# A change to a kernel

A Trainium2 kernel in raw Bass. Each change is traced through the code before it is run; then its result is given, and at the end why.

## The inputs

The reference program's inputs, by name, type and shape:

~~~text
x: float32 [4, 512, 256]
ctx_1024: float32 [4, 512, 256]
L0_xattn_Wq: float32 [256, 256]
L0_xattn_bq: float32 [256]
L0_xattn_Wk: float32 [256, 256]
L0_xattn_bk: float32 [256]
L0_xattn_Wv: float32 [256, 256]
L0_xattn_bv: float32 [256]
L0_xattn_Wo: float32 [256, 256]
L0_xattn_bo: float32 [256]
L0_ffn_w1: float32 [1024, 256]
L0_ffn_b1: float32 [1024]
L0_ffn_w2: float32 [256, 1024]
L0_ffn_b2: float32 [256]
~~~

## The kernel

This version passes the check below. Parts that the changes do not touch are left out, as marked.

~~~python
from contextlib import ExitStack
import numpy as np
import concourse.bass as bass
import concourse.mybir as mybir
F32 = mybir.dt.float32
BF16 = mybir.dt.bfloat16
I16 = mybir.dt.int16
I32 = mybir.dt.int32
ALU = mybir.AluOpType
ACT = mybir.ActivationFunctionType
AX = mybir.AxisListType
P = 128
NB, L, D = 4, 512, 256
H, DK = 16, 16
FF = 1024
NA = L // P
NC = D // P
NK = FF // P
TOPK = 6
NG = 2
GR = NB // NG * H
RE_E, IM_E, RE_O, IM_O = range(4)
NPART = 6
EPS = 1e-5
ABSENT = -3.0e38
SLOT = {0: 0, 3: 1, 2: 2, 1: 3}
def dft_constants():
    theta = 2.0 * np.pi / L
    t = np.arange(P)
    m = np.arange(P // 2)
    even = np.concatenate([4 * m, 4 * m + 2])
    odd = 4 * np.arange(P) + 1
    def cos(f, n):
        return np.cos(theta * (np.multiply.outer(f, n) % L))
    def sin(f, n):
        return np.sin(theta * (np.multiply.outer(f, n) % L))
# ... lines 37 to 43 left out
    def im_even(n):
        rows = -c_even * sin(even, n)
        rows[0] = np.cos(np.pi * n) / L
        return rows
    sign = np.where(np.arange(P) < 64, 1.0, -1.0)[:, None]
    to_signal = np.stack([np.concatenate([c_even * cos(even, t), sign * c_even * cos(even, t)], axis=1),
                       np.concatenate([im_even(t), sign * im_even(t)], axis=1),
                       np.concatenate([c * cos(odd, t), c * sin(odd, t)], axis=1),
                       np.concatenate([-c * sin(odd, t), c * cos(odd, t)], axis=1)], axis=1)
    k = np.arange(NPART)
    parts = np.stack([-np.isin(k, (1, 2, 4)).astype(float), -(k == 2).astype(float)], axis=1)
    return [np.ascontiguousarray(a, dtype=np.float32) for a in (forward, to_signal, np.eye(P), parts)]
def build(nc, x, ctx, wq_t, wkv_t, wo_t, bq, bkv, bo, w1_t, b1, w2_t, b2, c_forward, c_signal, c_eye, c_parts, out):
    es = ExitStack()
    with es:
        def sb(name, shape, dt=F32):
            return es.enter_context(nc.sbuf_tensor(name, shape, dt))
        def sem(name):
            return es.enter_context(nc.semaphore(name))
# ... lines 63 to 71 left out
        w1f = sb("w1f", [P, NC * FF])
        w2f = sb("w2f", [P, NC * FF])
        bq_row = sb("bq_row", [1, D])
        bkv_row = sb("bkv_row", [1, 2 * D])
        bkv_dc = sb("bkv_dc", [1, 2 * D])
        bo_all = sb("bo_all", [P, D])
        b1_all = sb("b1_all", [NPART, FF])
        b2_all = sb("b2_all", [P, D])
        res = sb("res", [P, NB, NA, D])
        ctx_in = sb("ctx_in", [P, 2, NA, D])
        stats = sb("stats", [P, NA, 6])
        mv = sb("mv", [P, NA, 2])
        rstd = sb("rstd", [P, NA])
        xn = sb("xn", [P, NA, D])
# ... lines 86 to 93 left out
        kv_f = sb("kv_f", [P, NB, 4, 2 * D])
# ... lines 95 to 130 left out
        xraw = sb("xraw", [P, NA])
        xround = sb("xround", [P, NA, D], I16)
        xdeq = sb("xdeq", [P, NB, NA])
        xq = sb("xq", [P, NA, D], BF16)
        xq_t = sb("xq_t", [P, NB, NA, NC, P], BF16)
        hid = [w[:, k * FF:(k + 1) * FF] for w in (w1f, w2f) for k in range(2)]
        b1_part = sb("b1_part", [NPART, FF], BF16)
        b1_rows = sb("b1_rows", [NPART, FF], BF16)
        parts = sb("parts", [NPART, 2])
        aug = sb("aug", [P, NA, NPART], BF16)
        aug_t = sb("aug_t", [NPART, NB, NA, P], BF16)
        winv = sb("winv", [P, 1])
        s_part = sb("s_part", [P, NA])
        s_full = sb("s_full", [P, NA])
        hsquare = x_f[:].rearrange("p c n -> p (c n)")
# ... lines 146 to 156 left out
        wsum = sb("wsum", [P, 2])
        wtot = sb("wtot", [P, 2])
# ... lines 159 to 169 left out
        psum = es.enter_context(nc.psum_tensor("psum", [P, 8, L], F32))
        def bank(i):
            return psum[:, i, :]
        K_BANKS, Q_BANKS, A_BANKS = 0, 4, 6
        I_BANKS, O_BANKS, X_BANKS = 6, 2, 4
        M_BANKS = (A_BANKS, 0)
        G_BANKS = (3, 1)
        H_BANKS, Y_BANKS, T_BANKS = 0, 4, 6
        def tile(m, j, back):
            return m - (back - j + NA - 1) // NA, (j - back) % NA, m * NA + (j - back)
        ROUNDED, TURNED, COPIED, SUMMED, FINISHED = 2, 3, 4, 5, 6
        def needed(count):
            return not isinstance(count, int) or count > 0
        def t_bank(i):
            return bank(T_BANKS + i).bitcast(BF16)
        def x_bank(i):
            return bank(X_BANKS + i).bitcast(BF16)
        def rows(g):
            return slice(g * GR, (g + 1) * GR)
        s = {}
        for name in ("c_fwd_in", "wq_in", "wkv_in", "bias_in", "late_in", "b1_in", "b1_step", "b1_made", "s_full_made", "s_hi_made", "s_part_made", "s_mid_made", "aug_made", "w1_in", "w2_in", "x_in0", "x_in1", "x_in2", "x_in3", "c_in0", "c_in1", "c_in2", "c_in3",
                     "consts", "zeros_made", "stats_made", "mv_made", "rstd_t", "rstd_made", "xn_made", "x_sum_made", "xs_made",
                     "c_sum_made", "cs_made", "spec_done", "spec_copied", "q_done", "kv_done", "kv_copied",
                     "bkv_made", "kv_biased", "q_biased", "prod_made", "prod_used", "res_made",
                     "wabs_made", "wtot_made", "wmean_made", "wdeq_made", "wscale_made", "w_step", "w_quantised",
                     "cross_made", "corr_done", "corr_even_copied", "corr_made", "max_made", "neg_made", "sent_made",
                     "rest_made", "exp_made", "mask_made", "gsum_made", "grec_made", "g_made", "g_t_done", "g_t_copied",
                     "g_sum_made", "gs_made", "g_f_done", "g_f_copied", "g_ready",
                     "m_ab", "out_re_made", "m_cd", "out_im_made", "at_done", "pm_copied", "at_used",
                     "stats2_made", "mv2_made", "xc_made", "xmax_made", "xv_made", "xve_made", "xr_made", "xraw_made", "xm_made", "xinv_made", "xscale_made", "xround", "xq_made", "b2_added",
# ... lines 200 to 206 left out
        def by_heads(ap):
            return ap.rearrange("p f (h d) -> p f h d", d=DK)
        block = es.enter_context(nc.Block())
        @block.sync
        def _(sp):
            sp.dma_start(ctx_in[:, 0], ctx_v[:, 0]).then_inc(s["c_in0"], 16)
            sp.dma_start(forward[:], c_forward).then_inc(s["c_fwd_in"], 16)
            sp.dma_start(res[:, 0], x_v[:, 0]).then_inc(s["x_in0"], 16)
            sp.dma_start(wkv[:], wkv_t.rearrange("(c p) n -> p c n", p=P)).then_inc(s["wkv_in"], 16)
            sp.dma_start(wq[:], wq_t.rearrange("(c p) n -> p c n", p=P)).then_inc(s["wq_in"], 16)
            sp.dma_start(bq_row[:], bq.unsqueeze(0)).then_inc(s["bias_in"], 16)
            sp.dma_start(bkv_row[:], bkv.unsqueeze(0)).then_inc(s["bias_in"], 16)
            sp.dma_start(bo_all[:], bo.partition_broadcast(P)).then_inc(s["bias_in"], 16)
            sp.dma_start(b1_all[:], b1.partition_broadcast(NPART)).then_inc(s["b1_in"], 16)
            sp.dma_start(parts[:], c_parts).then_inc(s["b1_in"], 16)
            sp.dma_start(res[:, 1], x_v[:, 1]).then_inc(s["x_in1"], 16)
            sp.dma_start(ctx_in[:, 1], ctx_v[:, 1]).then_inc(s["c_in1"], 16)
            sp.dma_start(res[:, 2], x_v[:, 2]).then_inc(s["x_in2"], 16)
            sp.dma_start(w1f[:].rearrange("p (c n) -> p c n", c=NC), w1_t.rearrange("(c p) n -> p c n", p=P)).then_inc(s["w1_in"], 16)
            sp.dma_start(w2f[:].rearrange("p (c n) -> p c n", c=NK), w2_t.rearrange("(c p) n -> p c n", p=P)).then_inc(s["w2_in"], 16)
            sp.dma_start(res[:, 3], x_v[:, 3]).then_inc(s["x_in3"], 16)
            sp.dma_start(eye[:], c_eye).then_inc(s["late_in"], 16)
            sp.dma_start(to_signal[:], c_signal).then_inc(s["late_in"], 16)
            sp.dma_start(wo[:], wo_t.rearrange("(c p) n -> p c n", p=P)).then_inc(s["late_in"], 16)
            sp.dma_start(b2_all[:], b2.partition_broadcast(P)).then_inc(s["late_in"], 16)
            for n in (2, 3):
                sp.wait_ge(s["cs_made"], n - 1)
                sp.dma_start(ctx_in[:, n % 2], ctx_v[:, n]).then_inc(s[f"c_in{n}"], 16)
            with sp.Fori(0, NB) as m:
                for j in range(NA):
                    sp.wait_ge(s["y_made"], m * NA + (j + 1))
                    sp.dma_start(out_v[:, m, j], res[:, m, j]).then_inc(s["stored"], 16)
            sp.wait_ge(s["stored"], 16 * NA * NB)
        LATE = 4 * 16
        @block.tensor
        def _(pe):
            def spectrum(dst, even, odd, c, done):
                cols = slice(c * P, (c + 1) * P)
                parts = dst.rearrange("q (k f) -> q k f", k=4)
                pe.matmul(parts[:, 0:2, 0:64], even[:, 0, cols], forward[:, 0:128].rearrange("p (k f) -> p k f", k=2),
                          start=True, stop=False)
                pe.matmul(parts[:, 0:2, 64:128], even[:, 1, cols], forward[:, 128:256].rearrange("p (k f) -> p k f", k=2),
                          start=False, stop=False)
                pe.matmul(dst[:, 256:512], odd[:, 0, cols], forward[:, 256:512], start=False, stop=False)
                pe.matmul(dst[:, 256:512], odd[:, 1, cols], forward[:, 512:768], start=False, stop=True).then_inc(done, 1)
            def keep_busy(b, count):
                for _ in range(count):
                    pe.matmul(bank(b), zeros[:, 0:P], zeros[:], start=True, stop=True)
            pe.wait_ge(s["zeros_made"], 1)
            keep_busy(K_BANKS, 12)
            pe.wait_ge(s["c_fwd_in"], 16)
            def transform(n, before_kv=None, after_kv=None, after_q=None):
                for k in range(2):
                    even, odd, made = ((c_even, c_odd, s["cs_made"]), (x_even, x_odd, s["xs_made"]))[k]
# ... lines 261 to 318 left out
            def turn_g(g):
                pe.wait_ge(s["g_made"], g + 1)
                if g == 0:
                    pe.wait_ge(s["kv_copied"], 4 * (NB - 1))
                for a in range(NA):
                    mm = pe.transpose(psum[:, G_BANKS[g], a * GR:(a + 1) * GR], chosen[:, a * P:(a + 1) * P], eye[0:GR, 0:GR])
                mm.then_inc(s["g_t_done"], 1)
# ... lines 326 to 353 left out
            def project(n, half):
                if half == 0:
                    pe.wait_ge(s["at_used"], n * 4 + 2)
                for k in range(2):
                    a = 2 * half + k
                    for c in range(NC):
                        mm = pe.matmul(psum[:, O_BANKS + half, k * D:(k + 1) * D], out_t[:, c, SLOT[a], :], wo[:, c, :],
                                       start=(c == 0), stop=(c == NC - 1))
                mm.then_inc(s["at_done"], 1)
# ... lines 363 to 385 left out
            project(1, 1)
            pe.wait_ge(s["consts"], 3)
            for n in (2, 3):
                inverse(n, 0)
# ... lines 390 to 407 left out
            def turn_h(m, j):
                m, j, t = tile(m, j, TURNED)
                pe.wait_ge(s["hq_made"], t + 1)
                if needed(t - 1):
                    pe.wait_ge(s["ht_copied"], t - 1)
                for k in range(NK):
                    mm = pe.transpose(t_bank(j % 2)[:, k * P:(k + 1) * P], hq[:, j % 2, k * P:(k + 1) * P], eye16[:])
                mm.then_inc(s["ht_done"], 1)
            def down(m, j):
                m, j, t = tile(m, j, SUMMED)
                pe.wait_ge(s["ht_copied"], t + 1)
                if needed(t - 1):
                    pe.wait_ge(s["y_made"], t - 1)
                for k in range(NK):
                    mm = pe.matmul(psum[:, Y_BANKS + j % 2, 0:D], hq_t[:, j % 2, k, :], w2q[:, k, :],
                                   start=(k == 0), stop=(k == NK - 1))
                mm.then_inc(s["y_done"], 1)
            pe.wait_ge(s["w_quantised"], 2)
            pe.wait_ge(s["b1_made"], 1)
            for m in (0, 1):
                for j in range(NA):
                    if (m, j) == (0, 1):
                        pe.wait_ge(s["at_used"], 4 * NB)
                    up(m, j)
                    if (m, j) == (0, 2):
# ... lines 433 to 453 left out
        @block.scalar
        def _(act):
            def copy_spectra(n, k):
                for c in range(NC):
                    act.wait_ge(s["spec_done"], n * 4 + (2 * k + c + 1))
                    act.copy((c_f, x_f)[k][:, c, :], bank(A_BANKS + c)).then_inc(s["spec_copied"], 1)
            def copy_kv(n, ft):
                act.wait_ge(s["kv_done"], n * 4 + (ft + 1))
                act.copy(kv_f[:, n, ft, :], bank(K_BANKS + ft)).then_inc(s["kv_copied"], 1)
            def exponents(g):
                act.wait_ge(s["neg_made"], g + 1)
                act.wait_ge(s["corr_made"], g + 1)
                act.activation(expd[:], corr[:, 0:L], ACT.Exp, bias=neg_top[:, 0:1], scale=1.0 / DK).then_inc(s["exp_made"], 1)
            def copy_corr_even(g):
                act.wait_ge(s["corr_done"], g * 2 + 1)
                act.copy(corr_even[:], psum[0:GR, M_BANKS[g] + 1, 0:2 * P]).then_inc(s["corr_even_copied"], 1)
            def copy_g(g):
                act.wait_ge(s["g_t_done"], g + 1)
                act.copy(g_t[:, :, rows(g)], psum[:, G_BANKS[g], 0:NA * GR].rearrange("p (a n) -> p a n", a=NA)).then_inc(s["g_t_copied"], 1)
            act.wait_ge(s["consts"], 1)
            act.activation(warm[:], half_neg[:, 0:1], ACT.Exp)
            for n in range(NB):
                copy_spectra(n, 0)
                if n:
                    copy_spectra(n, 1)
                if n == 3:
                    copy_g(0)
                for ft in range(4):
                    if (n, ft) == (2, 2):
                        copy_corr_even(0)
                    copy_kv(n, ft)
                if n == 0:
                    copy_spectra(n, 1)
                if n == 2:
                    exponents(0)
            def inverse_copy(n, c):
                act.wait_ge(s["at_done"], n * 4 + (c + 1))
                act.copy(pm[:, c], psum[:, I_BANKS + c, 0:2 * P]).then_inc(s["pm_copied"], 1)
            def centre(n):
                act.wait_ge(s["mv2_made"], n + 1)
                if n:
                    act.wait_ge(s["xround"], n)
                for a in range(NA):
                    ins = act.activation(xc[:, a, :], res[:, n, a, :], ACT.Identity, bias=mv[:, a, 0:1], scale=-1.0)
                ins.then_inc(s["xc_made"], 1)
            def copy_x(n):
                act.wait_ge(s["xt_done"], n + 1)
                act.copy(aug_t[:, n].rearrange("k a r -> k (a r)").bitcast(I32), x_bank(1)[0:NPART, 0:NA * P].bitcast(I32)).then_inc(s["xt_copied"], 1)
                act.copy(xq_t[:, n].rearrange("p a c r -> p (a c r)").bitcast(I32), x_bank(0).bitcast(I32)).then_inc(s["xt_copied"], 1)
            inverse_copy(0, 0)
# ... lines 504 to 519 left out
            def gelu(m, j):
                _, _, t = tile(m, j, 0)
                act.wait_ge(s["h_done"], t + 1)
                if needed(t - 3):
                    act.wait_ge(s["hq_made"], t - 3)
                hb = psum[:, H_BANKS + 2 * (j % 2):H_BANKS + 2 * (j % 2) + 2, :].rearrange("p k n -> p (k n)")
                act.activation(hid[j], hb, ACT.Gelu, scale=xdeq[:, m, j:j + 1]).then_inc(s["hid_made"], 1)
            def square(m, j):
                _, _, t = tile(m, j, 0)
                act.wait_ge(s["hid_made"], t + 1)
                act.activation(hsquare, hid[j], ACT.Square, scale=FF ** -0.5, accum_out=hss[:, j:j + 1]).then_inc(s["hss_made"], 1)
            def copy_h(m, j):
                m, j, t = tile(m, j, COPIED)
                act.wait_ge(s["ht_done"], t + 1)
                if needed(t - 1):
                    act.wait_ge(s["y_done"], t - 1)
                act.copy(hq_t[:, j % 2].rearrange("p k r -> p (k r)").bitcast(I32), t_bank(j % 2).bitcast(I32)).then_inc(s["ht_copied"], 1)
# ... lines 537 to 551 left out
                    copy_h(m, j)
                    square(m, j)
            for j in range(COPIED):
                copy_h(NB, j)
        @block.vector
        def _(dve):
            def normalise(n, between=None):
                for a in range(NA):
                    ins = dve.bn_stats(stats[:, a, :], res[:, n, a, :])
                ins.then_inc(s["stats_made"], 1)
                dve.wait_ge(s["stats_made"], n + 1)
                for a in range(NA):
                    ins = dve.bn_aggr(mv[:, a, :], stats[:, a, :])
                ins.then_inc(s["mv_made"], 1)
                if between:
                    between()
                dve.wait_ge(s["rstd_made"], n + 1)
                for a in range(NA):
                    ins = dve.tensor_scalar(xn[:, a, :], res[:, n, a, :], mv[:, a, 0:1], rstd[:, a:a + 1], ALU.subtract, ALU.mult)
                ins.then_inc(s["xn_made"], 1)
            def combine_x(n):
                dve.wait_ge(s["xn_made"], n + 1)
                dve.tensor_tensor(x_sum[:], xn[:, 0:2, :], xn[:, 2:4, :], ALU.add).then_inc(s["x_sum_made"], 1)
                if n:
                    dve.wait_ge(s["spec_done"], n * 4)
                dve.tensor_tensor(x_odd[:], xn[:, 0:2, :], xn[:, 2:4, :], ALU.subtract)
                dve.wait_ge(s["x_sum_made"], n + 1)
                dve.tensor_tensor(x_even[:, 0, :], x_sum[:, 0, :], x_sum[:, 1, :], ALU.add)
                dve.tensor_tensor(x_even[:, 1, :], x_sum[:, 0, :], x_sum[:, 1, :], ALU.subtract).then_inc(s["xs_made"], 1)
            def multiply(n):
                for fam in range(2):
                    q = psum[:, Q_BANKS + fam, :].rearrange("p (k d) -> p k d", k=2)
                    k_re, k_im = kv_f[:, n, 2 * fam, 0:D], kv_f[:, n, 2 * fam + 1, 0:D]
                    dve.wait_ge(s["q_done"], n * 2 + (fam + 1))
                    if fam == 0:
                        dve.scalar_tensor_tensor(q[0:1, 0, :], bq_row[:], float(L), q[0:1, 0, :], ALU.mult, ALU.add).then_inc(s["q_biased"], 1)
                        dve.wait_ge(s["kv_biased"], n + 1)
                        dve.wait_ge(s["q_biased"], n + 1)
                    dve.wait_ge(s["kv_copied"], n * 4 + (2 * fam + 2))
                    dve.tensor_tensor(prod[:, 0:2, :], q, kv_f[:, n, 2 * fam:2 * fam + 2, 0:D], ALU.mult)
                    dve.tensor_tensor(prod[:, 2, :], q[:, 1, :], k_re, ALU.mult)
                    dve.tensor_tensor(prod[:, 3, :], q[:, 0, :], k_im, ALU.mult).then_inc(s["prod_made"], 1)
                    dve.wait_ge(s["prod_made"], n * 2 + (fam + 1))
                    dve.tensor_reduce(prod_sum[:, fam, :, bass.ds(n * H, H)], prod[:].rearrange("p k (h d) -> p k h d", d=DK),
                                      AX.X, ALU.add).then_inc(s["prod_used"], 1)
                    dve.wait_ge(s["prod_used"], n * 2 + (fam + 1))
            dve.memset(zeros[:], 0.0).then_inc(s["zeros_made"], 1)
            dve.memset(half_neg[:], -0.5)
            dve.memset(eps[:], EPS)
            dve.memset(eps1[:], 1.0 + EPS)
            dve.memset(eps2[:], EPS * EPS)
            dve.memset(ones[:], 1.0)
            dve.memset(one_neg[:], -1.0).then_inc(s["consts"], 1)
            dve.memset(corr[:, L:L + 2], ABSENT).then_inc(s["consts"], 1)
            def sum_weights():
                for k, (w, arrived) in enumerate(((w1f, s["w1_in"]), (w2f, s["w2_in"]))):
                    dve.wait_ge(arrived, 16)
                    dve.tensor_reduce(wsum[:, k:k + 1], w[:], AX.X, ALU.add, apply_absolute_value=True).then_inc(s["wabs_made"], 1)
            def quantise_weights():
                dve.wait_ge(s["wtot_made"], 1)
                dve.tensor_scalar(wmean[:], wtot[:], 1.0 / (D * FF), 1e-5, ALU.mult, ALU.max).then_inc(s["wmean_made"], 1)
                dve.wait_ge(s["wmean_made"], 1)
                dve.tensor_scalar(wdeq[:], wmean[:], 1.0 / 127.0, None, ALU.mult).then_inc(s["wdeq_made"], 1)
                dve.wait_ge(s["wdeq_made"], 1)
                dve.reciprocal(winv[:], wdeq[:, 0:1])
                dve.reciprocal(wscale[:], wmean[:]).then_inc(s["wscale_made"], 1)
                dve.wait_ge(s["wscale_made"], 1)
                for k, (w, wq_) in enumerate(((w1f, w1q), (w2f, w2q))):
                    dve.tensor_scalar(wround, w[:], wscale[:, k:k + 1], 1.0, ALU.mult, ALU.min).then_inc(s["w_step"], 1)
                    dve.wait_ge(s["w_step"], k + 1)
                    dve.tensor_scalar(wq_[:].rearrange("p c n -> p (c n)"), wround, -1.0, None, ALU.max).then_inc(s["w_quantised"], 1)
                    dve.wait_ge(s["w_quantised"], k + 1)
            def part_b1():
                dve.wait_ge(s["b1_in"], 32)
                dve.tensor_copy(b1_part[:], b1_all[:]).then_inc(s["b1_step"], 1)
                dve.wait_ge(s["b1_step"], 1)
                dve.scalar_tensor_tensor(b1_all[:], b1_part[:], parts[:, 0:1], b1_all[:], ALU.mult, ALU.add).then_inc(s["b1_step"], 1)
            def part_b1_again():
                dve.wait_ge(s["b1_step"], 2)
                dve.tensor_copy(b1_part[:], b1_all[:]).then_inc(s["b1_step"], 1)
                dve.wait_ge(s["b1_step"], 3)
                dve.scalar_tensor_tensor(b1_rows[:], b1_part[:], parts[:, 1:2], b1_all[:], ALU.mult, ALU.add).then_inc(s["b1_made"], 1)
            def cross_spectra(g):
                r = rows(g)
                e_re, e_im = cross[:, RE_E:RE_O + 1:2, r], cross[:, IM_E:IM_O + 1:2, r]
                dve.tensor_tensor(e_re, prod_sum[:, :, 0, r], prod_sum[:, :, 1, r], ALU.add).then_inc(s["cross_made"], 1)
                dve.tensor_tensor(e_im, prod_sum[:, :, 2, r], prod_sum[:, :, 3, r], ALU.subtract).then_inc(s["cross_made"], 1)
                dve.wait_ge(s["cross_made"], g * 4 + 2)
                dve.tensor_copy(cross[0:1, RE_E, r], prod_sum[0:1, 0, 0, r]).then_inc(s["cross_made"], 1)
                dve.tensor_copy(cross[0:1, IM_E, r], prod_sum[0:1, 0, 1, r]).then_inc(s["cross_made"], 1)
            def choose(g):
                dve.wait_ge(s["corr_even_copied"], g + 1)
                dve.wait_ge(s["corr_done"], g * 2 + 2)
                even = corr_even[:].rearrange("n (a t) -> n a t", a=2)
                odd = psum[0:GR, M_BANKS[g], 0:2 * P].rearrange("n (a t) -> n a t", a=2)
                delays = corr[:, 0:L].rearrange("n (a t) -> n a t", a=NA)
                dve.tensor_tensor(delays[:, 0:4:3], even, odd, ALU.add)
                dve.tensor_tensor(delays[:, 2], even[:, 0], odd[:, 0], ALU.subtract)
                dve.tensor_tensor(delays[:, 1], even[:, 1], odd[:, 1], ALU.subtract).then_inc(s["corr_made"], 1)
                dve.wait_ge(s["corr_made"], g + 1)
                dve.max(top[:], corr[:, 0:L]).then_inc(s["max_made"], 1)
                dve.wait_ge(s["max_made"], g + 1)
                dve.tensor_scalar(neg_top[:], top[:, 0:1], -1.0 / DK, None, ALU.mult).then_inc(s["neg_made"], 1)
                dve.memset(top[:, TOPK:8], ABSENT).then_inc(s["sent_made"], 1)
                dve.wait_ge(s["sent_made"], g + 1)
                dve.match_replace(rest[:], top[:], corr[:], -1.0e38).then_inc(s["rest_made"], 1)
                dve.wait_ge(s["rest_made"], g + 1)
                dve.tensor_tensor(rest[:, 0:L], corr[:, 0:L], rest[:, 0:L], ALU.not_equal).then_inc(s["mask_made"], 1)
            def weigh(g):
                dve.wait_ge(s["mask_made"], g + 1)
                dve.wait_ge(s["exp_made"], g + 1)
                dve.tensor_tensor_reduce(out=expd[:], in0=expd[:], in1=rest[:, 0:L], scale=1.0, scalar=0.0,
                                         op0=ALU.mult, op1=ALU.add, accum_out=gsum[:]).then_inc(s["gsum_made"], 1)
                dve.wait_ge(s["gsum_made"], g + 1)
                dve.reciprocal(grec[:], gsum[:]).then_inc(s["grec_made"], 1)
                dve.wait_ge(s["grec_made"], g + 1)
                dve.tensor_scalar(chosen[:], expd[:], grec[:, 0:1], None, ALU.mult).then_inc(s["g_made"], 1)
            def combine_g(g):
                r = rows(g)
                dve.wait_ge(s["g_t_copied"], g + 1)
                dve.tensor_tensor(g_sum[:, :, r], g_t[:, 0:2, r], g_t[:, 2:4, r], ALU.add).then_inc(s["g_sum_made"], 1)
                dve.tensor_tensor(g_odd[:, :, r], g_t[:, 0:2, r], g_t[:, 2:4, r], ALU.subtract).then_inc(s["gs_made"], 1)
                dve.wait_ge(s["g_sum_made"], g + 1)
                dve.tensor_tensor(g_even[:, 0, r], g_sum[:, 0, r], g_sum[:, 1, r], ALU.add)
                dve.tensor_tensor(g_even[:, 1, r], g_sum[:, 0, r], g_sum[:, 1, r], ALU.subtract).then_inc(s["gs_made"], 1)
            def copy_g_spectrum(g):
                r = rows(g)
# ... lines 679 to 688 left out
            def g_of(g, n):
                return g[:, :, bass.ds(n * H, H)].unsqueeze(3).broadcast_to([P, 2, H, DK])
            def v_of(n, part):
                return by_heads(kv_f[:, n, part:part + 3:2, D:2 * D])
            def out_re_products(n):
                if n % (NB // NG) == 0:
                    dve.wait_ge(s["g_ready"], n // (NB // NG) * 3 + 3)
                if n:
                    dve.wait_ge(s["out_re_made"], n)
                dve.tensor_tensor(by_heads(m_a[:]), v_of(n, 0), g_of(g_re, n), ALU.mult)
                dve.tensor_tensor(by_heads(m_b[:]), v_of(n, 1), g_of(g_im, n), ALU.mult).then_inc(s["m_ab"], 1)
            def out_re(n):
                dve.wait_ge(s["m_ab"], n + 1)
                if n:
                    dve.wait_ge(s["at_done"], n * 4 - 2)
                dve.tensor_tensor(out_f[:, :, 0, :], m_a[:], m_b[:], ALU.subtract).then_inc(s["out_re_made"], 1)
            def inverse_out(n, c):
                dve.wait_ge(s["pm_copied"], n * 2 + (c + 1))
                odd = psum[:, I_BANKS + c, 2 * P:4 * P]
                dve.tensor_tensor(out_t[:, c, 0:2].rearrange("p a t -> p (a t)"), pm[:, c], odd, ALU.add)
                dve.tensor_tensor(out_t[:, c, 2:4].rearrange("p a t -> p (a t)"), pm[:, c], odd, ALU.subtract).then_inc(s["at_used"], 1)
            def add_residual(n, half):
                dve.wait_ge(s["at_done"], n * 4 + (3 + half))
                if half == 0:
                    dve.wait_ge(s["res_made"], n + 1)
                x1 = res[:, n, 2 * half:2 * half + 2, :].rearrange("p a d -> p (a d)")
                dve.tensor_tensor(x1, x1, bank(O_BANKS + half), ALU.add).then_inc(s["at_used"], 1)
            def stats2(n):
                dve.wait_ge(s["at_used"], n * 4 + 4)
                for a in range(NA):
                    ins = dve.bn_stats(stats[:, a, :], res[:, n, a, :])
                ins.then_inc(s["stats2_made"], 1)
            def mean_var2(n):
                dve.wait_ge(s["stats2_made"], n + 1)
                if n:
                    dve.wait_ge(s["xv_made"], n)
                for a in range(NA):
                    ins = dve.bn_aggr(mv[:, a, :], stats[:, a, :])
                ins.then_inc(s["mv2_made"], 1)
            def row_max(n):
                dve.wait_ge(s["xc_made"], n + 1)
                dve.tensor_reduce(xmax[:], xc[:], AX.X, ALU.max, apply_absolute_value=True).then_inc(s["xmax_made"], 1)
            def x_raw(n):
                dve.wait_ge(s["xmax_made"], n + 1)
                dve.wait_ge(s["xr_made"], n + 1)
                dve.tensor_tensor(xraw[:], xmax[:], xr[:], ALU.mult).then_inc(s["xraw_made"], 1)
            def x_clip(n):
                dve.wait_ge(s["xraw_made"], n + 1)
                dve.tensor_scalar(xm[:], xraw[:], 1e-5, None, ALU.max).then_inc(s["xm_made"], 1)
            def x_inverse(n):
                dve.wait_ge(s["xm_made"], n + 1)
                if n:
                    dve.wait_ge(s["s_full_made"], n)
                dve.reciprocal(xinv[:], xm[:]).then_inc(s["xinv_made"], 1)
                dve.tensor_scalar(xdeq[:, n], xm[:], wdeq[:, 0:1], None, ALU.mult)
            def x_scale(n):
                dve.wait_ge(s["xinv_made"], n + 1)
                dve.scalar_tensor_tensor(xscale[:], xinv[:], -127.0, xr[:], ALU.mult, ALU.mult).then_inc(s["xscale_made"], 1)
            def quantise_x(n):
                dve.wait_ge(s["xscale_made"], n + 1)
                if n:
                    dve.wait_ge(s["xq_made"], n)
                for a in range(NA):
                    ins = dve.tensor_scalar(xround[:, a, :], xc[:, a, :], xscale[:, a:a + 1], None, ALU.mult)
                ins.then_inc(s["xround"], 1)
                dve.wait_ge(s["xround"], n + 1)
                if n:
                    dve.wait_ge(s["xt_done"], n)
                dve.tensor_copy(xq[:].rearrange("p a d -> p (a d)"), xround[:].rearrange("p a d -> p (a d)")).then_inc(s["xq_made"], 1)
            dve.wait_ge(s["c_in0"], 16)
            dve.tensor_tensor(c_sum[:], ctx_in[:, 0, 0:2, :], ctx_in[:, 0, 2:4, :], ALU.add).then_inc(s["c_sum_made"], 1)
            dve.tensor_tensor(c_odd[:], ctx_in[:, 0, 0:2, :], ctx_in[:, 0, 2:4, :], ALU.subtract)
            dve.wait_ge(s["c_sum_made"], 1)
            dve.tensor_tensor(c_even[:, 0, :], c_sum[:, 0, :], c_sum[:, 1, :], ALU.add)
            dve.tensor_tensor(c_even[:, 1, :], c_sum[:, 0, :], c_sum[:, 1, :], ALU.subtract).then_inc(s["cs_made"], 1)
            dve.wait_ge(s["x_in0"], 16)
            normalise(0)
            combine_x(0)
            dve.wait_ge(s["bias_in"], 48)
            dve.tensor_scalar(bkv_dc[:], bkv_row[:], float(L), None, ALU.mult).then_inc(s["bkv_made"], 1)
            dve.wait_ge(s["x_in1"], 16)
            normalise(1, between=part_b1)
            combine_x(1)
            sum_weights()
            multiply(0)
            dve.wait_ge(s["x_in2"], 16)
            normalise(2, between=part_b1_again)
            combine_x(2)
            quantise_weights()
            multiply(1)
            cross_spectra(0)
            dve.wait_ge(s["x_in3"], 16)
            normalise(3, between=lambda: choose(0))
            combine_x(3)
            weigh(0)
            dve.wait_ge(s["late_in"], LATE)
            dve.tensor_copy(eye16[:], eye[:]).then_inc(s["consts"], 1)
            multiply(2)
            combine_g(0)
            copy_g_spectrum(0)
            out_re_products(0)
# ... lines 790 to 833 left out
            def hidden_max(m, j):
                _, _, t = tile(m, j, 0)
                dve.wait_ge(s["hid_made"], t + 1)
                dve.tensor_reduce(hmax[:, j:j + 1], hid[j], AX.X, ALU.max, apply_absolute_value=True).then_inc(s["hmax_made"], 1)
            def quantise_h(m, j):
                m, j, t = tile(m, j, ROUNDED)
                dve.wait_ge(s["hscale_made"], t + 1)
                dve.tensor_scalar(hround[:, j % 2, :], hid[j], hscale[:, j:j + 1], 127.0, ALU.mult, ALU.mult).then_inc(s["hround"], 1)
            def whole_h(m, j):
                m, j, t = tile(m, j, ROUNDED)
                dve.wait_ge(s["hround"], t + 1)
                if needed(t - 1):
                    dve.wait_ge(s["ht_done"], t - 1)
                dve.tensor_copy(hq[:, j % 2, :], hround[:, j % 2, :]).then_inc(s["hq_made"], 1)
            def finish(m, j):
                m, j, t = tile(m, j, FINISHED)
                dve.wait_ge(s["y_done"], t + 1)
                dve.wait_ge(s["hdeq_made"], t + 1)
                dve.wait_ge(s["b2_added"], t + 1)
                dve.scalar_tensor_tensor(res[:, m, j, :], psum[:, Y_BANKS + j % 2, 0:D], hdeq[:, j:j + 1],
                                         res[:, m, j, :], ALU.mult, ALU.add).then_inc(s["y_made"], 1)
            hidden_max(0, 0)
            quantise_x(2)
# ... lines 857 to 886 left out
                    whole_h(NB, j)
        @block.gpsimd
        def _(pool):
            def layer_rstd(n):
                pool.wait_ge(s["mv_made"], n + 1)
                pool.tensor_scalar(var_all[:], mv[:, :, 1], 1.0, EPS, ALU.mult, ALU.add).then_inc(s["rstd_t"], 1)
                pool.wait_ge(s["rstd_t"], n + 1)
                pool.tensor_tensor(rstd[:], var_all[:], half_neg[:], ALU.pow).then_inc(s["rstd_made"], 1)
            def combine(n):
                p = n % 2
                pool.wait_ge(s[f"c_in{n}"], 16)
                pool.wait_ge(s["cs_made"], n)
                pool.tensor_tensor(c_sum[:], ctx_in[:, p, 0:2, :], ctx_in[:, p, 2:4, :], ALU.add).then_inc(s["c_sum_made"], 1)
                if n:
                    pool.wait_ge(s["spec_done"], n * 4 - 2)
                pool.tensor_tensor(c_odd[:], ctx_in[:, p, 0:2, :], ctx_in[:, p, 2:4, :], ALU.subtract)
                pool.wait_ge(s["c_sum_made"], n + 1)
                pool.tensor_tensor(c_even[:, 0, :], c_sum[:, 0, :], c_sum[:, 1, :], ALU.add)
                pool.tensor_tensor(c_even[:, 1, :], c_sum[:, 0, :], c_sum[:, 1, :], ALU.subtract).then_inc(s["cs_made"], 1)
            def bias_kv(n):
                pool.wait_ge(s["kv_copied"], n * 4 + 1)
                row = kv_f[0:1, n, RE_E, :]
                pool.tensor_tensor(row, row, bkv_dc[:], ALU.add).then_inc(s["kv_biased"], 1)
            def bias_res(n):
                pool.wait_ge(s["xn_made"], n + 1)
                pool.tensor_tensor(res[:, n], res[:, n], bo_all[:].unsqueeze(1).broadcast_to([P, NA, D]), ALU.add).then_inc(s["res_made"], 1)
            pool.wait_ge(s["consts"], 1)
            layer_rstd(0)
            for n in range(NB):
                if n == 2:
                    combine(3)
                if n + 1 < NB:
                    layer_rstd(n + 1)
                if n == 0:
                    pool.wait_ge(s["bkv_made"], 1)
                bias_kv(n)
                if n < 2:
                    combine(n + 1)
                if n == 0:
                    pool.wait_ge(s["wabs_made"], 2)
                    pool.partition_all_reduce(wtot[:], wsum[:], P, bass.bass_isa.ReduceOp.add).then_inc(s["wtot_made"], 1)
                bias_res(n)
            def g_of(g, n):
                return g[:, :, bass.ds(n * H, H)].unsqueeze(3).broadcast_to([P, 2, H, DK])
            def v_of(n, part):
                return by_heads(kv_f[:, n, part:part + 3:2, D:2 * D])
            def out_im_products(n):
                if n % (NB // NG) == 0:
                    pool.wait_ge(s["g_ready"], n // (NB // NG) * 3 + 3)
                if n:
                    pool.wait_ge(s["out_im_made"], n)
                pool.tensor_tensor(by_heads(m_c[:]), v_of(n, 1), g_of(g_rx, n), ALU.mult)
                pool.tensor_tensor(by_heads(m_d[:]), v_of(n, 0), g_of(g_im, n), ALU.mult).then_inc(s["m_cd"], 1)
            def out_im(n):
                pool.wait_ge(s["m_cd"], n + 1)
                if n:
                    pool.wait_ge(s["at_done"], n * 4 - 2)
                pool.tensor_tensor(out_f[:, :, 1, :], m_c[:], m_d[:], ALU.add).then_inc(s["out_im_made"], 1)
            def h_math(m, j, others=False):
                p = slice(j, j + 1)
                _, _, t = tile(m, j, 0)
                pool.wait_ge(s["hss_made"], t + 1)
                pool.tensor_tensor(hms[:, p], hss[:, p], eps[:, 0:1], ALU.add).then_inc(s["hms_made"], 1)
                if others:
                    h_deq(m, j)
# ... lines 952 to 962 left out
            def h_deq(m, j):
                m, j, t = tile(m, j, TURNED)
                if needed(t - 3):
                    pool.wait_ge(s["y_made"], t - 3)
                p = slice(j, j + 1)
                pool.tensor_tensor(hdeq[:, p], hm[:, p], wdeq[:, 1:2], ALU.mult).then_inc(s["hdeq_made"], 1)
            def x_rms(n):
                pool.wait_ge(s["mv2_made"], n + 1)
                pool.tensor_tensor(xv[:], mv[:, :, 1], eps1[:], ALU.mult).then_inc(s["xv_made"], 1)
                pool.wait_ge(s["xv_made"], n + 1)
                pool.tensor_tensor(xve[:], xv[:], eps2[:], ALU.add).then_inc(s["xve_made"], 1)
                pool.wait_ge(s["xve_made"], n + 1)
                if n:
                    pool.wait_ge(s["xscale_made"], n)
                pool.tensor_tensor(xr[:], xve[:], half_neg[:], ALU.pow).then_inc(s["xr_made"], 1)
# ... lines 978 to 990 left out
            def add_b2(m, j):
                m, j, _ = tile(m, j, TURNED)
                if j == 0:
                    pool.wait_ge(s["xc_made"], m + 1)
                pool.tensor_tensor(res[:, m, j, :], res[:, m, j, :], b2_all[:], ALU.add).then_inc(s["b2_added"], 1)
# ... lines 996 to 1025 left out
def kernel(**inputs):
    import concourse.bacc as bacc
    from concourse.bass_utils import run_bass_kernel_spmd
    def given(name):
        return np.ascontiguousarray(inputs[name])
    def turned(name):
        return np.ascontiguousarray(np.asarray(inputs[name]).T)
    forward, to_signal, eye, parts = dft_constants()
# ... lines 1034 to 1052 left out
    args = [nc.dram_tensor(f"in_{k}", a.shape, mybir.dt.from_np(a.dtype), kind="ExternalInput").ap() for k, a in arrays.items()]
    out = nc.dram_tensor("out", (NB, L, D), F32, kind="ExternalOutput").ap()
# ... lines 1055 to 1058 left out
~~~

## The check

Each version is built for the chip and then run in the instruction-level simulator with its race detector on. The run must end, and the outputs must be finite and agree with the reference within bounds. A version can fail by a data race, a semaphore race, a deadlock, NaN or inf, wrong values, a read of memory that it has not written, or a refusal by the build. The simulator fills memory that was never written with NaN and refuses most reads of bytes that still belong to an earlier tile.

## Change 1, to the kernel above

~~~diff
--- before.py
+++ after.py
@@ -21,6 +21,7 @@
 GR = NB // NG * H
 RE_E, IM_E, RE_O, IM_O = range(4)
 NPART = 6
+B_SEG = 16
 EPS = 1e-5
 ABSENT = -3.0e38
 SLOT = {0: 0, 3: 1, 2: 2, 1: 3}
@@ -51,7 +52,7 @@
                        np.concatenate([c * cos(odd, t), c * sin(odd, t)], axis=1),
                        np.concatenate([-c * sin(odd, t), c * cos(odd, t)], axis=1)], axis=1)
     k = np.arange(NPART)
-    parts = np.stack([-np.isin(k, (1, 2, 4)).astype(float), -(k == 2).astype(float)], axis=1)
+    parts = np.repeat(np.stack([-np.isin(k, (1, 2, 4)).astype(float), -(k == 2).astype(float)], axis=1), B_SEG, axis=0)
     return [np.ascontiguousarray(a, dtype=np.float32) for a in (forward, to_signal, np.eye(P), parts)]
 def build(nc, x, ctx, wq_t, wkv_t, wo_t, bq, bkv, bo, w1_t, b1, w2_t, b2, c_forward, c_signal, c_eye, c_parts, out):
     es = ExitStack()
@@ -75,7 +76,7 @@
         bkv_row = sb("bkv_row", [1, 2 * D])
         bkv_dc = sb("bkv_dc", [1, 2 * D])
         bo_all = sb("bo_all", [P, D])
-        b1_all = sb("b1_all", [NPART, FF])
+        b1_all = sb("b1_all", [NPART * B_SEG, FF // B_SEG])
         b2_all = sb("b2_all", [P, D])
         res = sb("res", [P, NB, NA, D])
         ctx_in = sb("ctx_in", [P, 2, NA, D])
@@ -134,9 +135,12 @@
         xq = sb("xq", [P, NA, D], BF16)
         xq_t = sb("xq_t", [P, NB, NA, NC, P], BF16)
         hid = [w[:, k * FF:(k + 1) * FF] for w in (w1f, w2f) for k in range(2)]
-        b1_part = sb("b1_part", [NPART, FF], BF16)
+        b1_part = sb("b1_part", [NPART * B_SEG, FF // B_SEG], BF16)
+        b1_split = sb("b1_split", [NPART * B_SEG, FF // B_SEG], BF16)
         b1_rows = sb("b1_rows", [NPART, FF], BF16)
-        parts = sb("parts", [NPART, 2])
+        parts = sb("parts", [NPART * B_SEG, 2])
+        neg_mean = sb("neg_mean", [P, NA])
+        xn_bias = sb("xn_bias", [P, NA])
         aug = sb("aug", [P, NA, NPART], BF16)
         aug_t = sb("aug_t", [NPART, NB, NA, P], BF16)
         winv = sb("winv", [P, 1])
@@ -188,9 +192,9 @@
             return slice(g * GR, (g + 1) * GR)
         s = {}
         for name in ("c_fwd_in", "wq_in", "wkv_in", "bias_in", "late_in", "b1_in", "b1_step", "b1_made", "s_full_made", "s_hi_made", "s_part_made", "s_mid_made", "aug_made", "w1_in", "w2_in", "x_in0", "x_in1", "x_in2", "x_in3", "c_in0", "c_in1", "c_in2", "c_in3",
-                     "consts", "zeros_made", "stats_made", "mv_made", "rstd_t", "rstd_made", "xn_made", "x_sum_made", "xs_made",
+                     "consts", "zeros_made", "stats_made", "mv_made", "rstd_t", "rstd_made", "neg_mean_made", "xn_bias_made", "b1_split_made", "xn_made", "x_sum_made", "xs_made",
                      "c_sum_made", "cs_made", "spec_done", "spec_copied", "q_done", "kv_done", "kv_copied",
-                     "bkv_made", "kv_biased", "q_biased", "prod_made", "prod_used", "res_made",
+                     "bkv_made", "kv_biased", "q_biased", "prod_made", "prod_used", "res_made0", "res_made1", "res_made2", "res_made3",
                      "wabs_made", "wtot_made", "wmean_made", "wdeq_made", "wscale_made", "w_step", "w_quantised",
                      "cross_made", "corr_done", "corr_even_copied", "corr_made", "max_made", "neg_made", "sent_made",
                      "rest_made", "exp_made", "mask_made", "gsum_made", "grec_made", "g_made", "g_t_done", "g_t_copied",
@@ -217,7 +221,8 @@
             sp.dma_start(bq_row[:], bq.unsqueeze(0)).then_inc(s["bias_in"], 16)
             sp.dma_start(bkv_row[:], bkv.unsqueeze(0)).then_inc(s["bias_in"], 16)
             sp.dma_start(bo_all[:], bo.partition_broadcast(P)).then_inc(s["bias_in"], 16)
-            sp.dma_start(b1_all[:], b1.partition_broadcast(NPART)).then_inc(s["b1_in"], 16)
+            for k in range(NPART):
+                sp.dma_start(b1_all[k * B_SEG:(k + 1) * B_SEG, :], b1.rearrange("(s f) -> s f", s=B_SEG)).then_inc(s["b1_in"], 16)
             sp.dma_start(parts[:], c_parts).then_inc(s["b1_in"], 16)
             sp.dma_start(res[:, 1], x_v[:, 1]).then_inc(s["x_in1"], 16)
             sp.dma_start(ctx_in[:, 1], ctx_v[:, 1]).then_inc(s["c_in1"], 16)
@@ -232,6 +237,9 @@
             for n in (2, 3):
                 sp.wait_ge(s["cs_made"], n - 1)
                 sp.dma_start(ctx_in[:, n % 2], ctx_v[:, n]).then_inc(s[f"c_in{n}"], 16)
+            sp.wait_ge(s["b1_split_made"], 1)
+            for k in range(NPART):
+                sp.dma_start(b1_rows[k:k + 1, :], b1_split[k * B_SEG:(k + 1) * B_SEG, :]).then_inc(s["b1_made"], 16)
             with sp.Fori(0, NB) as m:
                 for j in range(NA):
                     sp.wait_ge(s["y_made"], m * NA + (j + 1))
@@ -423,7 +431,7 @@
                                    start=(k == 0), stop=(k == NK - 1))
                 mm.then_inc(s["y_done"], 1)
             pe.wait_ge(s["w_quantised"], 2)
-            pe.wait_ge(s["b1_made"], 1)
+            pe.wait_ge(s["b1_made"], 16 * NPART)
             for m in (0, 1):
                 for j in range(NA):
                     if (m, j) == (0, 1):
@@ -457,8 +465,21 @@
                 for c in range(NC):
                     act.wait_ge(s["spec_done"], n * 4 + (2 * k + c + 1))
                     act.copy((c_f, x_f)[k][:, c, :], bank(A_BANKS + c)).then_inc(s["spec_copied"], 1)
+            def normalise(n):
+                act.wait_ge(s["xn_bias_made"], n + 1)
+                if n:
+                    act.wait_ge(s["xs_made"], n)
+                for a in range(NA):
+                    ins = act.activation(xn[:, a, :], res[:, n, a, :], ACT.Identity, bias=xn_bias[:, a:a + 1], scale=rstd[:, a:a + 1])
+                ins.then_inc(s["xn_made"], 1)
+            def sum_weights():
+                for k, (w, arrived) in enumerate(((w1f, s["w1_in"]), (w2f, s["w2_in"]))):
+                    act.wait_ge(arrived, 16)
+                    act.activation(kv_f[:, 2 + k].rearrange("p t n -> p (t n)"), w[:], ACT.Abs, accum_out=wsum[:, k:k + 1]).then_inc(s["wabs_made"], 1)
             def copy_kv(n, ft):
                 act.wait_ge(s["kv_done"], n * 4 + (ft + 1))
+                if n >= 2:
+                    act.wait_ge(s["wabs_made"], n - 1)
                 act.copy(kv_f[:, n, ft, :], bank(K_BANKS + ft)).then_inc(s["kv_copied"], 1)
             def exponents(g):
                 act.wait_ge(s["neg_made"], g + 1)
@@ -474,8 +495,12 @@
             act.activation(warm[:], half_neg[:, 0:1], ACT.Exp)
             for n in range(NB):
                 copy_spectra(n, 0)
+                if n == 0:
+                    normalise(0)
                 if n:
                     copy_spectra(n, 1)
+                    if n + 1 < NB:
+                        normalise(n + 1)
                 if n == 3:
                     copy_g(0)
                 for ft in range(4):
@@ -484,6 +509,9 @@
                     copy_kv(n, ft)
                 if n == 0:
                     copy_spectra(n, 1)
+                    normalise(1)
+                if n == 1:
+                    sum_weights()
                 if n == 2:
                     exponents(0)
             def inverse_copy(n, c):
@@ -555,20 +583,16 @@
                 copy_h(NB, j)
         @block.vector
         def _(dve):
-            def normalise(n, between=None):
+            def stats1(n):
                 for a in range(NA):
                     ins = dve.bn_stats(stats[:, a, :], res[:, n, a, :])
                 ins.then_inc(s["stats_made"], 1)
                 dve.wait_ge(s["stats_made"], n + 1)
+                if n:
+                    dve.wait_ge(s["xn_bias_made"], n)
                 for a in range(NA):
                     ins = dve.bn_aggr(mv[:, a, :], stats[:, a, :])
                 ins.then_inc(s["mv_made"], 1)
-                if between:
-                    between()
-                dve.wait_ge(s["rstd_made"], n + 1)
-                for a in range(NA):
-                    ins = dve.tensor_scalar(xn[:, a, :], res[:, n, a, :], mv[:, a, 0:1], rstd[:, a:a + 1], ALU.subtract, ALU.mult)
-                ins.then_inc(s["xn_made"], 1)
             def combine_x(n):
                 dve.wait_ge(s["xn_made"], n + 1)
                 dve.tensor_tensor(x_sum[:], xn[:, 0:2, :], xn[:, 2:4, :], ALU.add).then_inc(s["x_sum_made"], 1)
@@ -603,10 +627,6 @@
             dve.memset(ones[:], 1.0)
             dve.memset(one_neg[:], -1.0).then_inc(s["consts"], 1)
             dve.memset(corr[:, L:L + 2], ABSENT).then_inc(s["consts"], 1)
-            def sum_weights():
-                for k, (w, arrived) in enumerate(((w1f, s["w1_in"]), (w2f, s["w2_in"]))):
-                    dve.wait_ge(arrived, 16)
-                    dve.tensor_reduce(wsum[:, k:k + 1], w[:], AX.X, ALU.add, apply_absolute_value=True).then_inc(s["wabs_made"], 1)
             def quantise_weights():
                 dve.wait_ge(s["wtot_made"], 1)
                 dve.tensor_scalar(wmean[:], wtot[:], 1.0 / (D * FF), 1e-5, ALU.mult, ALU.max).then_inc(s["wmean_made"], 1)
@@ -622,15 +642,14 @@
                     dve.tensor_scalar(wq_[:].rearrange("p c n -> p (c n)"), wround, -1.0, None, ALU.max).then_inc(s["w_quantised"], 1)
                     dve.wait_ge(s["w_quantised"], k + 1)
             def part_b1():
-                dve.wait_ge(s["b1_in"], 32)
+                dve.wait_ge(s["b1_in"], 16 * (NPART + 1))
                 dve.tensor_copy(b1_part[:], b1_all[:]).then_inc(s["b1_step"], 1)
                 dve.wait_ge(s["b1_step"], 1)
                 dve.scalar_tensor_tensor(b1_all[:], b1_part[:], parts[:, 0:1], b1_all[:], ALU.mult, ALU.add).then_inc(s["b1_step"], 1)
-            def part_b1_again():
                 dve.wait_ge(s["b1_step"], 2)
                 dve.tensor_copy(b1_part[:], b1_all[:]).then_inc(s["b1_step"], 1)
                 dve.wait_ge(s["b1_step"], 3)
-                dve.scalar_tensor_tensor(b1_rows[:], b1_part[:], parts[:, 1:2], b1_all[:], ALU.mult, ALU.add).then_inc(s["b1_made"], 1)
+                dve.scalar_tensor_tensor(b1_split[:], b1_part[:], parts[:, 1:2], b1_all[:], ALU.mult, ALU.add).then_inc(s["b1_split_made"], 1)
             def cross_spectra(g):
                 r = rows(g)
                 e_re, e_im = cross[:, RE_E:RE_O + 1:2, r], cross[:, IM_E:IM_O + 1:2, r]
@@ -710,7 +729,7 @@
             def add_residual(n, half):
                 dve.wait_ge(s["at_done"], n * 4 + (3 + half))
                 if half == 0:
-                    dve.wait_ge(s["res_made"], n + 1)
+                    dve.wait_ge(s[f"res_made{n}"], 16)
                 x1 = res[:, n, 2 * half:2 * half + 2, :].rearrange("p a d -> p (a d)")
                 dve.tensor_tensor(x1, x1, bank(O_BANKS + half), ALU.add).then_inc(s["at_used"], 1)
             def stats2(n):
@@ -762,24 +781,25 @@
             dve.tensor_tensor(c_even[:, 0, :], c_sum[:, 0, :], c_sum[:, 1, :], ALU.add)
             dve.tensor_tensor(c_even[:, 1, :], c_sum[:, 0, :], c_sum[:, 1, :], ALU.subtract).then_inc(s["cs_made"], 1)
             dve.wait_ge(s["x_in0"], 16)
-            normalise(0)
-            combine_x(0)
+            stats1(0)
             dve.wait_ge(s["bias_in"], 48)
             dve.tensor_scalar(bkv_dc[:], bkv_row[:], float(L), None, ALU.mult).then_inc(s["bkv_made"], 1)
+            combine_x(0)
             dve.wait_ge(s["x_in1"], 16)
-            normalise(1, between=part_b1)
+            stats1(1)
+            part_b1()
             combine_x(1)
-            sum_weights()
+            dve.wait_ge(s["x_in2"], 16)
+            stats1(2)
             multiply(0)
-            dve.wait_ge(s["x_in2"], 16)
-            normalise(2, between=part_b1_again)
             combine_x(2)
-            quantise_weights()
+            dve.wait_ge(s["x_in3"], 16)
+            stats1(3)
             multiply(1)
             cross_spectra(0)
-            dve.wait_ge(s["x_in3"], 16)
-            normalise(3, between=lambda: choose(0))
             combine_x(3)
+            quantise_weights()
+            choose(0)
             weigh(0)
             dve.wait_ge(s["late_in"], LATE)
             dve.tensor_copy(eye16[:], eye[:]).then_inc(s["consts"], 1)
@@ -890,8 +910,14 @@
             def layer_rstd(n):
                 pool.wait_ge(s["mv_made"], n + 1)
                 pool.tensor_scalar(var_all[:], mv[:, :, 1], 1.0, EPS, ALU.mult, ALU.add).then_inc(s["rstd_t"], 1)
+                pool.tensor_scalar(neg_mean[:], mv[:, :, 0], -1.0, 0.0, ALU.mult, ALU.add).then_inc(s["neg_mean_made"], 1)
+                if n:
+                    pool.wait_ge(s["xn_made"], n)
                 pool.wait_ge(s["rstd_t"], n + 1)
                 pool.tensor_tensor(rstd[:], var_all[:], half_neg[:], ALU.pow).then_inc(s["rstd_made"], 1)
+                pool.wait_ge(s["neg_mean_made"], n + 1)
+                pool.wait_ge(s["rstd_made"], n + 1)
+                pool.tensor_tensor(xn_bias[:], neg_mean[:], rstd[:], ALU.mult).then_inc(s["xn_bias_made"], 1)
             def combine(n):
                 p = n % 2
                 pool.wait_ge(s[f"c_in{n}"], 16)
@@ -909,23 +935,27 @@
                 pool.tensor_tensor(row, row, bkv_dc[:], ALU.add).then_inc(s["kv_biased"], 1)
             def bias_res(n):
                 pool.wait_ge(s["xn_made"], n + 1)
-                pool.tensor_tensor(res[:, n], res[:, n], bo_all[:].unsqueeze(1).broadcast_to([P, NA, D]), ALU.add).then_inc(s["res_made"], 1)
+                pool.dma_start(res[:, n], bo_all[:].unsqueeze(1).broadcast_to([P, NA, D]), accum_op=ALU.add).then_inc(s[f"res_made{n}"], 16)
             pool.wait_ge(s["consts"], 1)
             layer_rstd(0)
-            for n in range(NB):
-                if n == 2:
-                    combine(3)
-                if n + 1 < NB:
-                    layer_rstd(n + 1)
-                if n == 0:
-                    pool.wait_ge(s["bkv_made"], 1)
-                bias_kv(n)
-                if n < 2:
-                    combine(n + 1)
-                if n == 0:
-                    pool.wait_ge(s["wabs_made"], 2)
-                    pool.partition_all_reduce(wtot[:], wsum[:], P, bass.bass_isa.ReduceOp.add).then_inc(s["wtot_made"], 1)
-                bias_res(n)
+            layer_rstd(1)
+            pool.wait_ge(s["bias_in"], 48)
+            bias_res(0)
+            combine(1)
+            pool.wait_ge(s["bkv_made"], 1)
+            bias_kv(0)
+            layer_rstd(2)
+            bias_res(1)
+            combine(2)
+            bias_kv(1)
+            layer_rstd(3)
+            bias_res(2)
+            pool.wait_ge(s["wabs_made"], 2)
+            pool.partition_all_reduce(wtot[:], wsum[:], P, bass.bass_isa.ReduceOp.add).then_inc(s["wtot_made"], 1)
+            combine(3)
+            bias_kv(2)
+            bias_res(3)
+            bias_kv(3)
             def g_of(g, n):
                 return g[:, :, bass.ds(n * H, H)].unsqueeze(3).broadcast_to([P, 2, H, DK])
             def v_of(n, part):
~~~

### Trace

1. The diff, in order.
- `B_SEG = 16`; `parts` is repeated to 96 rows; `b1_all`, `b1_part`, `parts` and the new `b1_split` use 96 partitions; `b1_rows` stays [6, 1024].
- New buffers `neg_mean`, `xn_bias`; new semaphores `neg_mean_made`, `xn_bias_made`, `b1_split_made`, `res_made0..3`.
- Sync: six loads of `b1_all`, and later six DMAs `b1_split` to `b1_rows` with `b1_made` += 16; tensor waits for 96.
- Scalar: gains `normalise`, `sum_weights` (scratch `kv_f[:, 2+k]`) and a wait in `copy_kv`.
- Vector: `stats1` replaces `normalise`; `sum_weights` goes; one `part_b1`; `quantise_weights` and `choose(0)` come after `combine_x(3)`.
- GpSimd: `layer_rstd` makes `xn_bias`; `bias_res` is an accumulating DMA; the main loop is unrolled in a new order.

2. b1 layout. Row k*16+s of `parts` holds factor k, by `np.repeat(..., B_SEG, axis=0)`. Row k*16+s of `b1_all` holds b1[64s:64s+64]. For k=2, rows 32..47 pair with part 2. The last DMA flattens rows k*16..k*16+15 into 16*64 = 1024 elements of row k, segment-major, the original order. The wait `16 * (NPART + 1)` = 112 is six b1 loads plus `parts`, all increments of `b1_in`, so sharing the semaphore leaves no partial meeting. `b1_step` goes 1, 2, 3 with a wait before each dependent step. `b1_made` totals 96, the tensor wait. Destination [1, 1024] against source [16, 64] have equal counts and each is a legal dim-0 pattern; whether the builder takes unequal shapes is not stated by the printed lines or by the Trainium skill. Space shrinks: `b1_all` from 4096 to 256 bytes per partition, `b1_part` from 2048 to 128.

3. Does `xn` get the right value? Bias is `neg_mean*rstd`, scale is `rstd`; ScalarE computes func(scale*in+bias), so x*rstd - mean*rstd, with per-partition pointer operands. That equals (x-mean)*rstd apart from rounding.

4. Reuse of `mv`, `rstd`, `xn_bias`, `neg_mean`. At n=1, `stats1` waits `xn_bias_made >= 1` before `bn_aggr`; the GpSimd reads of `mv` for n=0 precede that increment, since the final multiply waits for both `neg_mean_made` and `rstd_made`. `layer_rstd(1)` waits `mv_made >= 2`, which implies `xn_bias_made >= 1`, so `var_all` and `neg_mean` are no longer read. `rstd` is rewritten only after `xn_made >= 1`, when ScalarE has read it, and `xn_bias` after that. n=3 has the same chain with 3 and 4. `mean_var2(0)` follows `combine_x(3)`, whose `xn_made >= 4` implies all `mv` reads ended. The semaphores close it.

5. `stats` reuse: `bn_stats(1)` follows `combine_x(0)`, which waits `xn_made >= 1`, downstream of `mv_made 1`. `bn_stats(2)` follows `combine_x(1)`, `bn_stats(3)` follows `combine_x(2)`. The removed `rstd_made` wait is covered. `xn` reuse: `normalise(n)` waits `xs_made >= n`, incremented after both readers of `xn`. `x_sum` rewriting needs `xn_made n+1`, which needs `xs_made n`.

6. `res`: ScalarE reads it after `xn_bias_made`, which descends from `mv_made` and the Vector wait on `x_in`. `bias_res(n)` waits `xn_made n+1`, so both readers are done; `bo_all` is covered by `bias_in 48`. The Trainium skill says an accumulating DMA belongs on GpSimd and needs other accesses to the bytes kept away until its semaphore. `add_residual(n, 0)` waits the slot's own `res_made{n}` for the full 16, and half 1 follows in Vector order. The source repeats by a zero step, but the destination names each element once.

7. `sum_weights` writes `kv_f[:, 2]` and `kv_f[:, 3]`, each 4*512 = 2048, the width of `w[:]`. `copy_kv(2, ...)` waits `wabs_made >= 1`, `copy_kv(3, ...)` waits 2. No printed reader touches those slots earlier: `bias_kv(2)` waits `kv_copied 9`. Scratch contents are fully overwritten. Vector lost its own waits on `w1_in` and `w2_in`; it now reads w after `wtot_made`, from GpSimd after `wabs_made 2`, from ScalarE after both arrivals. The chain holds. The declaration of `wround` is left out; quantising later cannot be judged against an alias there.

8. Could the new order lock? First trips: GpSimd `layer_rstd(0)` needs `mv_made 1`; ScalarE copies spectra 1 and 2, then `normalise(0)`; Vector makes `bkv_dc` and `combine_x(0)`, giving `xs_made 1`. `layer_rstd(1)` needs `stats1(1)`, placed after `combine_x(0)`, and `xn_made 1`. Then `bias_res(0)`, `combine(1)` with `cs_made 1`, `spec_done 2`, and `bias_kv(0)` with `kv_copied 1`. ScalarE has copied kv of 0 before `normalise(1)`, which needs `xs_made 1` and `xn_bias_made 2`. All reachable.

9. Middle trip. Vector `combine_x(1)`, `stats1(2)`, `multiply(0)`: `kv_biased 1`, `kv_copied 4` are available. `layer_rstd(2)` gives `xn_bias_made 3`, ScalarE `normalise(2)` runs, `combine_x(2)` gives `xs_made 3`, `stats1(3)` gives `mv_made 4`. GpSimd `combine(2)` needs `spec_done 6`, `bias_kv(1)` needs `kv_copied 5`, from copies after `normalise(2)`. `layer_rstd(3)` follows. ScalarE runs `sum_weights` after kv of 1, with weight loads queued before sync's `cs_made` waits.

10. Late trip. ScalarE `copy_spectra(2, ...)`, `normalise(3)` with `xn_bias_made 4`, kv tiles 0 and 1, then `copy_corr_even(0)` needing `corr_done 1`. Vector reaches `multiply(1)` and `cross_spectra(0)` without needing kv of 2. `combine_x(3)` now precedes `choose(0)`: it needs `xn_made 4` and `spec_done 12`, and ScalarE consumes all spectra of n=2 before kv of 2. `quantise_weights` needs `wtot_made`; GpSimd before it needs only `xn_made 3` and `wabs_made 2`. Then `choose(0)` feeds `exponents(0)`, which precedes n=3; `weigh(0)` feeds `turn_g(0)` (`kv_copied 12`) and `copy_g(0)`. GpSimd `combine(3)` needs `spec_done 10`, `bias_kv(2)` needs 9 copies, `bias_kv(3)` 13. `transform` and `correlate` are partly left out; no printed line makes them wait on anything moved behind them. Sync's new wait on `b1_split_made` depends only on `part_b1`.

11. Names: the only printed user of `res_made` is changed to `f"res_made{n}"`. `if n:` in `mean_var2` and the literal loop `for n in (2, 3)` point to Python integers there. The 2048-element fp32 sums change by rounding only.

12. Weighing. No fault was found. The riskiest access is the accumulating DMA into `res[:, n]`, closed by `dve.wait_ge(s[f"res_made{n}"], 16)`. Remaining doubt is the unequal DMA shapes, hidden aliases of `kv_f` or `wround`, and the unseen tensor order. The forecast is a pass.

Verdict before the run: it passes the check (chance of passing: 80 in 100).

### Result

The version passed the check. It also gave the right result on a Trainium2 chip.

## Why change 1 passed

A near version failed with a semaphore race:

~~~text
SemaphoreRace: DVE (I-1581) waits for semaphore $147 res_made >= 16, which can be met by Pool (I-1982) (incremented it to 16) and also by Pool (I-2039) (incremented it to 64): on hardware the wait may pass after either.
~~~

From that version to this one:

~~~diff
--- before.py
+++ after.py
@@ -195,5 +195,5 @@
                      "consts", "zeros_made", "stats_made", "mv_made", "rstd_t", "rstd_made", "neg_mean_made", "xn_bias_made", "b1_split_made", "xn_made", "x_sum_made", "xs_made",
                      "c_sum_made", "cs_made", "spec_done", "spec_copied", "q_done", "kv_done", "kv_copied",
-                     "bkv_made", "kv_biased", "q_biased", "prod_made", "prod_used", "res_made",
+                     "bkv_made", "kv_biased", "q_biased", "prod_made", "prod_used", "res_made0", "res_made1", "res_made2", "res_made3",
                      "wabs_made", "wtot_made", "wmean_made", "wdeq_made", "wscale_made", "w_step", "w_quantised",
                      "cross_made", "corr_done", "corr_even_copied", "corr_made", "max_made", "neg_made", "sent_made",
@@ -730,5 +730,5 @@
                 dve.wait_ge(s["at_done"], n * 4 + (3 + half))
                 if half == 0:
-                    dve.wait_ge(s["res_made"], 16 * n + 16)
+                    dve.wait_ge(s[f"res_made{n}"], 16)
                 x1 = res[:, n, 2 * half:2 * half + 2, :].rearrange("p a d -> p (a d)")
                 dve.tensor_tensor(x1, x1, bank(O_BANKS + half), ALU.add).then_inc(s["at_used"], 1)
@@ -936,5 +936,5 @@
             def bias_res(n):
                 pool.wait_ge(s["xn_made"], n + 1)
-                pool.dma_start(res[:, n], bo_all[:].unsqueeze(1).broadcast_to([P, NA, D]), accum_op=ALU.add).then_inc(s["res_made"], 16)
+                pool.dma_start(res[:, n], bo_all[:].unsqueeze(1).broadcast_to([P, NA, D]), accum_op=ALU.add).then_inc(s[f"res_made{n}"], 16)
             pool.wait_ge(s["consts"], 1)
             layer_rstd(0)
~~~

The place most easily broken is `bias_res`. The Pool add became an accumulating DMA on `res[:, n]`, so its completion counts 16, and four such DMAs are issued. Each waits for `xn_made`, which orders its start after the readers of `res[:, n]`. No printed line makes one wait for an earlier one to complete.

The lines that hold it are `.then_inc(s[f"res_made{n}"], 16)` and `dve.wait_ge(s[f"res_made{n}"], 16)`. Each semaphore gets one DMA, so 16 can only mean that this DMA has landed before `add_residual(n, 0)` touches the slice. Half 1 follows on Vector.

The near version put all four on one `res_made` and waited for `16 * n + 16`. The message reports a wait for 16 that can be met by the increment to 16 and also by the increment to 64. Those are likely the DMAs for n = 0 and n = 3, and the wait that of n = 0.

The deciding rule is in the message and in the Trainium skill: DMAs run on up to 16 engines that finish independently, so with two in flight on one semaphore a count can be filled by the later one's increments. It asks for one semaphore per in-flight slot. The shared `b1_in` and `b1_made` are waited for only at their full totals, 112 and 96.

The trace in hindsight. The forecast was right. Step 6 decided it: it names the slot's own semaphore and the full 16, though it does not spell out what sharing one would do.

Step 10 is false in "GpSimd before it needs only `xn_made 3` and `wabs_made 2`". Before the all-reduce Pool also waits, among others, for `mv_made` 4, `kv_copied` 5 and `spec_done` 6; all are reached, so the conclusion stands.

Step 11 is false in "the only printed user of `res_made`". There are two, the increment in `bias_res` and the wait in `add_residual`; both are changed.

The result settles the doubts of step 12: the unequal DMA shapes build, and neither hidden aliases nor the unseen tensor order causes a failure.

To carry over. When a compute instruction that signals a shared, counted semaphore is turned into a DMA, check whether several such DMAs can be in flight and whether any wait uses an intermediate total while an increment it does not count is ordered neither after the wait nor after the increments it counts. If so, each in-flight slot needs its own semaphore, or waits only at the full total, or that increment needs such an order.
